# A change to a kernel

A Trainium2 kernel in Tile for eight cores. Each change is traced through the code before it is run; then its result is given, and at the end why.

## The inputs

From the reference program:

~~~python
kernel_name = 'mk_seq_preln_d1_jaxref_r8_a2981b'
_drawn_inputs = setup_float32
def setup_float32(seed: int=0):
    np.random.seed(seed)
    _w = jnp.asarray
    def _L0_attn_setup():
        import jax, jax.numpy as jnp
        import numpy as np
        D_K, D_MODEL, NUM_HEADS = (64, 128, 16)
        def _xavier(key, shape):
            fan_in, fan_out = (shape[-2], shape[-1])
            limit = float(np.sqrt(6.0 / (fan_in + fan_out)))
            return jax.random.uniform(key, shape, jnp.float32, -limit, limit)
        key = jax.random.key(0)
        kx, kq, kk, kv, ko = jax.random.split(key, 5)
        x = jax.random.normal(kx, (2, 256, D_MODEL), dtype=jnp.float32)
        w_q = _xavier(kq, (NUM_HEADS, D_MODEL, D_K))
        w_k = _xavier(kk, (NUM_HEADS, D_MODEL, D_K))
        w_v = _xavier(kv, (NUM_HEADS, D_MODEL, D_K))
        w_o = _xavier(ko, (NUM_HEADS * D_K, D_MODEL))
        return {'x': x, 'w_q': w_q, 'w_k': w_k, 'w_v': w_v, 'w_o': w_o}
    _L0_attn_in = _L0_attn_setup()
    def _L0_ffn_setup():
        import math
        import jax, jax.numpy as jnp
        import numpy as np
        B, S, D, F, E = (8, 256, 128, 512, 8)
        CAPACITY_FACTOR = 1.0
        key = jax.random.key(0)
        k1, k2, k3, k4 = jax.random.split(key, 4)
        x = jax.random.normal(k1, (B, S, D), dtype=jnp.float32)
        Wr = jax.random.normal(k2, (D, E), dtype=jnp.float32) * (1.0 / math.sqrt(D))
        W1 = jax.random.normal(k3, (E, D, F), dtype=jnp.float32) * (1.0 / math.sqrt(D))
        W2 = jax.random.normal(k4, (E, F, D), dtype=jnp.float32) * (1.0 / math.sqrt(F))
        return {'x': x, 'Wr': Wr, 'W1': W1, 'W2': W2}
    _L0_ffn_in = _L0_ffn_setup()
    _d = {'L0_attn_x': _L0_attn_in['x'], 'L0_attn_w_q': _L0_attn_in['w_q'], 'L0_attn_w_k': _L0_attn_in['w_k'], 'L0_attn_w_v': _L0_attn_in['w_v'], 'L0_attn_w_o': _L0_attn_in['w_o'], 'L0_ffn_Wr': _L0_ffn_in['Wr'], 'L0_ffn_W1': _L0_ffn_in['W1'], 'L0_ffn_W2': _L0_ffn_in['W2']}
    _x0 = _d['L0_attn_x']
    _d['L0_attn_x'] = jax.random.normal(jax.random.fold_in(jax.random.key(0), 1), (4, 1024, 128), dtype=_x0.dtype)
    del _x0
    return _d
def setup_float32(seed=0):
    import zlib
    import numpy as np
    out = dict(_drawn_inputs(seed))
    spreads = {}
    factors = {}
    for name, (base, spread) in spreads.items():
        noise = np.random.default_rng([zlib.crc32(name.encode()), seed]).standard_normal(out[name].shape)
        drawn = base * np.exp(spread * noise) if base else spread * noise
        out[name] = jnp.asarray(drawn.astype(out[name].dtype))
    for name, factor in factors.items():
        out[name] = (out[name] * factor).astype(out[name].dtype)
    return out
def setup_inputs():
    return {k: jnp.asarray(v).astype(jnp.bfloat16) for k, v in setup_float32(0).items()}
~~~

## The kernel

This version passes the check below. Parts that the changes do not touch are left out, as marked.

~~~python
import contextlib
import ml_dtypes
import numpy as np
import concourse.bass as bass
import concourse.tile as tile
from concourse import mybir
from concourse.libnrt import (
    PhysicalAddress,
    get_dma_mask_from_physical,
    logical_to_physical_core_id,
)
F32 = mybir.dt.float32
BF16 = mybir.dt.bfloat16
U32 = mybir.dt.uint32
ACTF = mybir.ActivationFunctionType
ALU = mybir.AluOpType
AX = mybir.AxisListType
POOL = mybir.EngineType.Pool
CHIP = [list(range(8))]
E_N = 8
S_BUFS, M_BUFS = 5, 3
CAP = 512.0
EPS = 1e-5
SHIFT, BIG, GATE = 20.0, 1e25, 12000.0
def input_shard_spec():
    return {"L0_attn_x": (("core_a", "core_b"), None, None)}
def route(arm, target_rank):
    rank = arm.logical % 8
    lg = arm.logical - rank + target_rank
    pd = logical_to_physical_core_id(lg, arm.node_id_4, trn_type="TRN2")
    pa = PhysicalAddress.from_phys(pd)
    mask = get_dma_mask_from_physical(arm.pa.phys, pd)
    return pa, mask
class Clocks:
    def __init__(self, m, s):
        self.pe = self.dve = self.act = 0
        self.m, self.s = [0] * m, [0] * s
        self.mi = self.si = self.none = 0
        self.exps_left = 64
        self.use_s = False
    def slot_free(self, kind):
        m = self.m[self.mi % len(self.m)]
        if kind == "any" and self.exps_left == 0:
            return min(m, self.s[self.si % len(self.s)])
        return m
    def do_task(self, start, cost, kind):
        self.pe = start + cost
        self.use_s = (
            kind == "any" and self.exps_left == 0
            and self.s[self.si % len(self.s)] < self.m[self.mi % len(self.m)]
        )
    def pick(self):
        if self.exps_left == 0 and self.act + 480 < self.dve + 598:
            return "act"
        return "dve"
    def hold(self):
        if self.use_s:
            ref = (self.s, self.si % len(self.s))
            self.si += 1
        else:
            ref = (self.m, self.mi % len(self.m))
            self.mi += 1
        ref[0][ref[1]] = 1e9
        return ref
    def release(self, ref, eng, cost):
        t = max(getattr(self, eng), self.pe + 200) + cost
        setattr(self, eng, t)
        ref[0][ref[1]] = t + 150
        return t + 150
    def evac(self, eng, cost):
        if eng == "none":
            t = self.pe + 200 + cost
            ref = self.hold()
            ref[0][ref[1]] = t
            return t
        return self.release(self.hold(), eng, cost)
    def qk_start(self, ready):
        n = len(self.s)
        f = [self.s[(self.si + i) % n] for i in range(4)]
        return max(self.pe, ready, f[0], f[1], max(f[2], f[3]) - 380)
    def do_qk(self, start, units=2):
        n = len(self.s)
        t = start + 110
        ends = []
        for _ in range(units):
            f = [(self.si + i) % n for i in range(2)]
            t = max(t, self.s[f[0]], self.s[f[1]]) + 264
            for k in f:
                self.act = max(self.act, t + 200) + 478
                self.s[k] = self.act + 150
            self.si += 2
            ends.append(self.act + 150)
            self.exps_left -= 1
        self.pe = t + 110
        return ends
def popcount(x):
    return bin(x).count("1")
def kernel(tc, ins, outs):
    nc = tc.nc
    x_in = ins["L0_attn_x"]
    wq_in, wk_in, wv_in = ins["L0_attn_w_q"], ins["L0_attn_w_k"], ins["L0_attn_w_v"]
    wo_in = ins["L0_attn_w_o"]
    wr_in, w1_in, w2_in = ins["L0_ffn_Wr"], ins["L0_ffn_W1"], ins["L0_ffn_W2"]
    out = outs[0]
    with (
        tc.sbuf_pool(name="const", bufs=1) as cp,
        tc.sbuf_pool(name="work", bufs=2) as wp,
        tc.sbuf_pool(name="exact", bufs=1) as fp,
        tc.psum_pool(name="psS", bufs=S_BUFS) as psS,
        tc.psum_pool(name="psM", bufs=M_BUFS) as psM,
    ):
        xt = cp.tile([128, 8, 128], BF16, name="xt")
        for hf, eng in ((0, nc.sync), (1, nc.scalar)):
            eng.dma_start(
                out=xt[:, 4 * hf:4 * hf + 4, :],
                in_=x_in[0, 512 * hf:512 * hf + 512, :].rearrange("(p j) d -> p j d", j=4),
            )
        nc.scalar.preload_act_table_set("natural_log_exp_and_others")
        spid = nc.sync.partition_id()
        spar = spid % 2
        wk = cp.tile([128, 8, 64], BF16, name="wk")
        wq = cp.tile([128, 8, 64], BF16, name="wq")
        wv = cp.tile([128, 8, 64], BF16, name="wv")
        for t, src in ((wk, wk_in), (wq, wq_in), (wv, wv_in)):
            nc.sync.dma_start(out=t[:], in_=src[bass.ds(spar * 8, 8), :, :].rearrange("h d k -> d h k"))
        wo = cp.tile([128, 4, 128], BF16, name="wo")
        nc.sync.dma_start(out=wo[:], in_=wo_in[bass.ds(spar * 512, 512), :].rearrange("(g p) d -> p g d", p=128))
        tri = np.zeros((8, 8, 5, 129), np.float32)
        tri[:, :, :4, :128] = np.tril(np.ones((8, 8), np.float32), -1)[:, :, None, None]
        tri[:, :, 4, 128] = 1.0
        tri = nc.inline_tensor(tri.reshape(8, 40, 129).astype(ml_dtypes.bfloat16), name="tri8")
        prevb = cp.tile([40, 129], BF16, name="prevb")
        nc.sync.dma_start(out=prevb[:], in_=tri[bass.ds(spid, 1), :, :].rearrange("o r m -> (o r) m"))
        wr = cp.tile([128, 8], BF16, name="wr")
        nc.sync.dma_start(out=wr[:], in_=wr_in[:, :])
        w1 = cp.tile([128, E_N, 512], BF16, name="w1")
        w2 = cp.tile([128, E_N, 4, 128], BF16, name="w2")
        for g in range(2):
            es = slice(4 * g, 4 * g + 4)
            nc.sync.dma_start(out=w1[:, es], in_=w1_in[es, :, :].rearrange("e d f -> d e f"))
            nc.sync.dma_start(out=w2[:, es], in_=w2_in[es, :, :].rearrange("e (p t) d -> p e t d", t=4))
        w1v = w1[:].rearrange("d e (p t) -> d e t p", t=4)
        wka = cp.tile([128, 16, 64], BF16, name="wka")
        wqa = cp.tile([128, 16, 64], BF16, name="wqa")
        wva = cp.tile([128, 16, 64], BF16, name="wva")
        for t, src in ((wka, wk_in), (wqa, wq_in), (wva, wv_in)):
            nc.sync.dma_start(out=t[:], in_=src[:, :, :].rearrange("h d k -> d h k"))
        woa = cp.tile([128, 8, 128], BF16, name="woa")
        nc.sync.dma_start(out=woa[:], in_=wo_in[:, :].rearrange("(g p) d -> p g d", p=128))
        ppar = nc.gpsimd.partition_id() % 2
        ident = cp.tile([128, 128], BF16, name="ident")
        nc.gpsimd.memset(ident[:], 1.0)
        nc.gpsimd.affine_select(
            out=ident[:], in_=ident[:], compare_op=ALU.is_equal, fill=0.0, base=0,
            pattern=[[-1, 128]], channel_multiplier=1,
        )
        vaug = [cp.tile([128, 8, 2, 65], BF16, name=f"vaug{i}") for i in range(4)]
        for v in vaug:
            nc.gpsimd.memset(v[:, :, :, 64:65], 1.0)
        lst = cp.tile([128, 128], BF16, name="lst")
        nc.gpsimd.memset(lst[:], 1.0)
        nc.gpsimd.affine_select(
            out=lst[:], in_=lst[:], compare_op=ALU.is_gt, fill=0.0, base=0,
            pattern=[[1, 128]], channel_multiplier=-1,
        )
        iota8 = cp.tile([128, 8], U32, name="iota8")
        nc.gpsimd.iota(iota8[:], pattern=[[1, 8]], base=0, channel_multiplier=0, allow_small_or_imprecise_dtypes=True)
        epst = cp.tile([128, 1], F32, name="epst")
        nc.vector.memset(epst[:], EPS)
        sel = cp.tile([128, 5, 128], BF16, name="sel")
# ... lines 171 to 174 left out
        def after(inst, name):
            tc.add_manual_dep(
                inst.ins, name,
                mybir.DependencyInfo(mybir.DependencyClass.NoSync, mybir.DependencyReason.SCHED_ONLY),
            )
        gate = cp.tile([128, 1], F32, name="gate")
        sq = cp.tile([128, 2], F32, name="sq")
        ones = cp.tile([128, 128], F32, name="ones")
        nc.gpsimd.memset(ones[:], 1.0)
        def weight_norm(i, w):
            junk = wp.tile([128, 8, 16], BF16, name="junk")
            i = nc.scalar.activation(junk[:], w[:, :, 0:64:4], ACTF.Square, accum_out=sq[:, i:i + 1])
            after(i, last["xn3"])
        def set_gate():
            n = mslot([128, 1], F32, "norm")
            for i in range(2):
                nc.tensor.matmul(n, lhsT=ones[:], rhs=sq[:, i:i + 1], start=(i == 0), stop=(i == 1))
            nc.vector.tensor_scalar(gate[:], n, 0.25 * GATE, None, op0=ALU.is_lt)
        sim = Clocks(M_BUFS, S_BUFS)
        psend = cp.tile([128, 4, 128], BF16, name="psend")
        precv = cp.tile([128, 4, 128], BF16, name="precv")
        cnt_send = cp.tile([5, 8], BF16, name="cnt_send")
        cnt_recv = cp.tile([40, 8], BF16, name="cnt_recv")
        osend = cp.tile([128, 4, 128], BF16, name="osend")
        orecvA = cp.tile([128, 8, 2, 128], BF16, name="orecvA")
        orecvB = cp.tile([128, 8, 2, 128], BF16, name="orecvB")
        cnt_send2 = cp.tile([5, 8], BF16, name="cnt_send2")
        cnt_recv2 = cp.tile([40, 8], BF16, name="cnt_recv2")
        osend2 = cp.tile([128, 4, 128], BF16, name="osend2")
        orecv2 = cp.tile([128, 8, 4, 128], BF16, name="orecv2")
        okn = cp.tile([1, 1], F32, name="okn")
        flag = cp.tile([1, 1], mybir.dt.int32, name="flag")
        nc.gpsimd.memset(orecvA[:], 0.0)
        nc.gpsimd.memset(orecvB[:], 0.0)
        def mslot(shape, dt, name):
            if sim.use_s:
                t = psS.tile([128, 4, 128], F32, name="S", tag="S")
                return t[:] if len(shape) == 3 and shape[1] == 4 else t[:, :shape[1], :]
            return psM.tile(shape, dt, name=name, tag="M")[:]
        xn = cp.tile([128, 8, 128], BF16, name="xn")
        xnTt = cp.tile([128, 2, 512], BF16, name="xnT")
        xnT = [xnTt[:, i, :] for i in range(2)]
        xnTo = cp.tile([128, 512], BF16, name="xnTo")
        bown = cp.tile([128, 4, 128], F32, name="bown")
        base = [cp.tile([128, 2, 128], F32, name=f"base{j}") for j in range(4)]
        lnt = []
        for hf in range(2):
            lnt.append([
                cp.tile(shp, F32, name=f"ln{hf}{i}") for i, shp in enumerate(([128, 4, 6], [128, 4, 2], [128, 4], [128, 4], [128, 4]))
            ])
        def ln1_stats(hf, js):
            st = lnt[hf][0]
            for j in js:
                nc.vector.bn_stats(st[:, j, :], xt[:, 4 * hf + j, :])
        def ln1_rstd(hf):
            st, mv, lnv, rstd, nb = lnt[hf]
            for j in range(4):
                nc.vector.bn_aggr(mv[:, j, :], st[:, j, :])
            nc.scalar.activation(lnv[:], mv[:, :, 1], ACTF.Ln, bias=epst[:])
            nc.scalar.activation(rstd[:], lnv[:], ACTF.Exp, scale=-0.5)
        def ln1_norm(hf, js):
            st, mv, lnv, rstd, nb = lnt[hf]
            if js[0] == 0:
                nc.vector.scalar_tensor_tensor(nb[:], mv[:, :, 0], -1.0, rstd[:], op0=ALU.mult, op1=ALU.mult)
# ... lines 239 to 247 left out
        def ln1_tp(hf):
            tp = mslot([128, 4, 128], BF16, "tp")
            for j in range(4):
                nc.tensor.transpose(tp[:, j, :], xn[:, 4 * hf + j, :], ident[:])
            nc.vector.tensor_copy(xnT[hf].rearrange("d (j p) -> d j p", j=4), tp)
        def ln1_base():
          for j in range(4):
            for hf in range(2):
                nc.gpsimd.tensor_tensor(base[j][:, hf], xt[:, 4 * hf + j], xn[:, 4 * hf + j], op=ALU.add)
        woc = cp.tile([128, 4, 128], BF16, name="woc")
        wom = cp.tile([128, 4], F32, name="wom")
        def centre_wo():
            i = nc.vector.tensor_reduce(wom[:], wo[:], axis=AX.X, op=ALU.add)
            after(i, last["part0"])
            nc.vector.tensor_scalar(wom[:], wom[:], 1.0 / 128, None, op0=ALU.mult)
            for g in range(4):
                i = nc.gpsimd.tensor_scalar(woc[:, g, :], wo[:, g, :], wom[:, g:g + 1], None, op0=ALU.subtract)
                after(i, last["pair0"])
        warm = cp.tile([128, 256], BF16, name="warm")
        nc.vector.memset(warm[:], 0.0)
        KT = [[cp.tile([128, 512], BF16, name=f"KT{i}_{c}") for c in range(2)] for i in range(4)]
        QT = [cp.tile([128, 2, 512], BF16, name=f"QT{i}") for i in range(4)]
        QL = [cp.tile([128, 2, 128], BF16, name=f"QL{i}") for i in range(4)]
        def hpw(w, hp):
            return w[:, 2 * hp:2 * hp + 2, :].rearrange("d h k -> d (h k)")
        def evac(eng, dst, src):
            if eng == "act":
                nc.scalar.copy(dst, src)
            else:
                nc.vector.tensor_copy(dst, src)
        def proj_kq(w, hp, dst, hf, eng="dve"):
            ps = mslot([128, 512], F32, "pj")
            nc.tensor.matmul(ps, lhsT=hpw(w, hp), rhs=xnT[hf], start=True, stop=True)
            if w is wk:
                nc.vector.tensor_scalar(dst, ps, gate[:], None, op0=ALU.mult)
            else:
                evac(eng, dst, ps)
        def proj_v(hp, hf, eng="dve"):
            ps = mslot([128, 4, 128], F32, "pv")
            for j in range(4):
                nc.tensor.matmul(
                    ps[:, j, :], lhsT=xnT[hf][:, 128 * j:128 * j + 128], rhs=hpw(wv, hp), start=True, stop=True
                )
            evac(eng, vaug[hp][:, 4 * hf:4 * hf + 4, :, 0:64], ps.rearrange("p j (h k) -> p j h k", h=2))
        def last_q(hp):
            nc.gpsimd.tensor_copy(QL[hp][:, 0, :], QT[hp][:, bass.ds(ppar, 1), 384:512].rearrange("p o c -> p (o c)"))
            nc.gpsimd.tensor_copy(QL[hp][:, 1, :], QT[hp][:, bass.ds(1 - ppar, 1), 384:512].rearrange("p o c -> p (o c)"))
        rdy = {}
        def proj_task(hp, parts):
            for kind, hf in parts:
                yield 0, 264
                if kind == "k":
                    proj_kq(wk, hp, KT[hp][hf][:], hf)
                elif kind == "q":
                    proj_kq(wq, hp, QT[hp][:, hf, :], hf)
                else:
                    proj_v(hp, hf)
                rdy[kind, hp, hf] = sim.evac("dve", 598)
                if kind == "q" and ("q", hp, 1 - hf) in rdy:
                    last_q(hp)
        zb = [cp.tile([128, 512], BF16, name=f"zb{i}") for i in range(8)]
        rcs = cp.tile([128, 8, 8], F32, name="rcs")
        def qcols(hp, qb):
            if qb % 4 == 3:
                return QL[hp][:, qb // 4, :]
            return QT[hp][:, qb // 4, 128 * (qb % 4):128 * (qb % 4) + 128]
        def qk(hp, qb, kh):
            q = qcols(hp, qb)
            p = wp.tile([128, 2, 4, 128], BF16, name="P", tag="P", bufs=12)
            s = [psS.tile([128, 4, 128], F32, name="S", tag="S") for _ in range(2)]
            for k in range(4):
                for i in range(2):
                    nc.tensor.matmul(
                        s[i][:, k, :], lhsT=KT[hp][kh][64 * i:64 * i + 64, 128 * k:128 * k + 128],
                        rhs=q[64 * i:64 * i + 64, :], start=True, stop=True,
                    )
            for i in range(2):
                e = nc.scalar.activation(p[:, i], s[i][:], ACTF.Exp, bias=-SHIFT, scale=0.125)
            last["exp"] = e.ins.name
            return p
        def pv_mms(o, hp, kh, p):
            for i in range(2):
                for k in range(4):
                    nc.tensor.matmul(
                        o[:, i, :], lhsT=p[:, i, k, :], rhs=vaug[hp][:, 4 * kh + k, i, :],
                        start=(kh == 0 and i == 0 and k == 0), stop=(kh == 1 and k == 3), skip_group_check=True,
                    )
        def pv_norm(o, hp, qb):
            rc = rcs[:, qb, 2 * hp:2 * hp + 2]
            nc.vector.reciprocal(rc, o[:, :, 64])
            i = nc.vector.tensor_tensor(
                zb[qb][:, 128 * hp:128 * hp + 128].rearrange("p (i k) -> p i k", i=2),
                o[:, :, 0:64], rc[:, :, None].to_broadcast([128, 2, 64]), op=ALU.mult,
            )
            last["pvn"] = i.ins.name
        oks = cp.tile([128, 8], F32, name="oks")
        okb = cp.tile([128, 8], BF16, name="okb")
        def in_range(dst, qb, also):
            sums = rcs[:, qb, :]
            t = wp.tile([128, 8], F32, name="rng")
            u = wp.tile([128, 8], F32, name="rng2")
            nc.gpsimd.tensor_scalar(t[:], sums, BIG, None, op0=ALU.is_le)
            nc.gpsimd.tensor_scalar(u[:], sums, 1.0 / BIG, None, op0=ALU.is_ge)
            nc.gpsimd.tensor_tensor(t[:], t[:], also, op=ALU.mult)
            nc.gpsimd.tensor_tensor(dst, t[:], u[:], op=ALU.mult)
        part = [cp.tile([128, 2, 128], F32, name=f"part{j}") for j in range(3)]
        OH = cp.tile([128, 4, 8], BF16, name="OH")
        hres = cp.tile([128, 4, 128], F32, name="hres")
        hpre = cp.tile([128, 4, 128], F32, name="hpre")
        ysb = [cp.tile([128, 128], F32, name=f"ysb{j}") for j in range(4)]
        zrdy = {}
        zT3 = cp.tile([128, 4, 128], BF16, name="zT3")
        hT3 = cp.tile([128, 128], BF16, name="hT3")
        hc = cp.tile([128, 2, 128], BF16, name="hc")
        def pre_last():
            st = wp.tile([128, 6], F32, name="st2")
            mv = wp.tile([128, 2], F32, name="mv2")
            hcf = cp.tile([128, 128], F32, name="hcf")
            nc.vector.bn_stats(st[:], hpre[:, 3, :])
            nc.vector.bn_aggr(mv[:], st[:])
            nc.gpsimd.tensor_tensor(hcf[:], hpre[:, 3, :], mv[:, 0:1].to_broadcast([128, 128]), op=ALU.subtract)
            nc.gpsimd.tensor_copy(hc[:, 0, :], hcf[:])
            nc.gpsimd.tensor_tensor(hc[:, 1, :], hcf[:], hc[:, 0, :], op=ALU.subtract)
        def z_attn(qb, then=None):
            yield max(zrdy[qb]), 264
            tp = mslot([128, 4, 128], BF16, "ztp")
            for g in range(4):
                nc.tensor.transpose(tp[:, g, :], zb[qb][:, 128 * g:128 * g + 128], ident[:])
            zT = wp.tile([128, 4, 128], BF16, name="zT")
            nc.vector.tensor_copy(zT[:], tp)
            r = sim.evac("dve", 331)
            yield r, 264
            a = mslot([128, 128], F32, "attn")
# ... lines 381 to 386 left out
            else:
                nc.vector.tensor_copy(psend[:, 3, :], a)
            r = sim.evac("dve", 200)
            if then is not None:
                then(r)
        def exact():
            pa = psM.tile([128, 4, 128], F32, name="fa", tag="M")[:]
            pb = psM.tile([128, 4, 128], F32, name="fb", tag="M")[:]
# ... lines 395 to 397 left out
            h2 = fp.tile([128, 128], BF16, name="fh2")
            ysbx = fp.tile([128, 4, 128], F32, name="fy")
            qT = fp.tile([64, 4, 128], BF16, name="fqT")
            kT = fp.tile([64, 2, 512], BF16, name="fkT")
            vt = fp.tile([128, 8, 64], BF16, name="fv")
            pr = fp.tile([128, 2, 512], BF16, name="fpr")
            pT = fp.tile([128, 8, 128], BF16, name="fpT")
            zt = fp.tile([128, 64, 64], BF16, name="fz")
            m2 = fp.tile([128, 2], F32, name="fm2")
            nm = fp.tile([128, 1], F32, name="fnm")
            s2 = fp.tile([128, 2], F32, name="fs2")
            rs = fp.tile([128, 1], F32, name="frs")
            at = lambda t, i: t[:, bass.ds(i, 1), :].rearrange("p o d -> p (o d)")
            def transposes(src):
                for k in range(8):
                    nc.tensor.matmul(ps[k // 4][:, k % 4, :], lhsT=src(k), rhs=ident[:], start=True, stop=True)
                for hf in range(2):
                    nc.vector.tensor_copy(pT[:, 4 * hf:4 * hf + 4, :], ps[hf])
            with tc.For_i(0, 16) as h:
                nc.tensor.matmul(fl(pa)[0:64], lhsT=at(wqa, h), rhs=xnTo[:], start=True, stop=True)
                nc.vector.tensor_copy(fl(qT[:]), fl(pa)[0:64])
# ... lines 419 to 426 left out
                nc.vector.tensor_copy(fl(vt[:]), fl(pa))
                with tc.For_i(0, 4) as j:
                    for hf in range(2):
                        nc.tensor.matmul(fl(ps[hf]), lhsT=at(qT, j), rhs=kT[:, hf, :], start=True, stop=True)
                        nc.vector.tensor_reduce(m2[:, hf:hf + 1], fl(ps[hf]), axis=AX.X, op=ALU.max)
                    nc.vector.tensor_scalar(nm[:], m2[:, 0:1], m2[:, 1:2], -0.125, op0=ALU.max, op1=ALU.mult)
                    for hf in range(2):
                        nc.scalar.activation(
# ... lines 435 to 444 left out
            h2Tf = fp.tile([128, 128], BF16, name="fh2T")
            ohf = fp.tile([128, 8], F32, name="fohf")
            hsf = fp.tile([128, 4, 128], BF16, name="fhs")
            with tc.For_i(0, 4) as j:
# ... lines 449 to 457 left out
                lgs = fp.tile([128, 8], F32, name="lgs")
# ... lines 459 to 462 left out
                nc.vector.memset(acc, 0.0)
                with tc.For_i(0, E_N) as e:
                    for t in range(4):
                        nc.tensor.matmul(
# ... lines 467 to 478 left out
            own = fp.tile([5, 8], BF16, name="fown")
# ... lines 480 to 485 left out
            kp = fp.tile([128, 4, 8], F32, name="fkp")
# ... lines 487 to 493 left out
        def fallback():
            n = mslot([128, 8], F32, "nok")
            nc.tensor.matmul(n[0:1, :], lhsT=prevb[:, 128:129], rhs=cnt_recv[:], start=True, stop=True)
            nc.vector.tensor_reduce(okn[:], n[0:1, :], axis=AX.X, op=ALU.min)
            nc.vector.tensor_scalar(flag[:], okn[:], 1023.5, None, op0=ALU.is_lt)
            val = nc.values_load(
                flag[0:1, 0:1], min_val=0, max_val=1,
                skip_runtime_bounds_check_because="the flag is the result of a comparison",
            )
            with tc.If(val != 0, preferred_fallthrough_block=True):
                exact()
        def ln_rstd(pool, h, behind=None):
            st = pool.tile([128, 6], F32, name="st2")
            mv = pool.tile([128, 2], F32, name="mv2")
            nc.vector.bn_stats(st[:], h)
            nc.vector.bn_aggr(mv[:], st[:])
            return mv[:, 0:1], rstd_of(pool, mv, behind)
        def rstd_of(pool, mv, behind=None):
            lnv = pool.tile([128, 1], F32, name="lnv2")
            rstd = pool.tile([128, 1], F32, name="rstd2")
            i = nc.scalar.activation(lnv[:], mv[:, 1:2], ACTF.Ln, bias=epst[:])
            if behind is not None:
                after(i, behind)
            nc.scalar.activation(rstd[:], lnv[:], ACTF.Exp, scale=-0.5)
            return rstd[:]
        def onehot(pool, j, lg, ohf):
            mx = pool.tile([128, 8], F32, name="mx")
            nc.vector.max(mx[:], lg)
            mi = pool.tile([128, 8], U32, name="mi")
            nc.vector.max_index(mi[:], mx[:], lg)
            blk = OH[:, j:j + 1, :] if isinstance(j, int) else OH[:, bass.ds(j, 1), :]
            blk = blk.rearrange("p o e -> p (o e)")
            nc.vector.tensor_tensor(blk, iota8[:], mi[:, 0:1].to_broadcast([128, 8]), op=ALU.is_equal)
            eng = nc.vector if pool is fp else nc.gpsimd
            eng.tensor_copy(ohf, blk)
            return mx[:, 0:1]
        def weight(pool, j, lg, mx, ohf, scale=None):
            nmx = pool.tile([128, 1], F32, name="nmx")
            nc.vector.tensor_scalar(nmx[:], mx, -1.0 if scale is None else scale, None if scale is None else -1.0,
                                    op0=ALU.mult, **({} if scale is None else {"op1": ALU.mult}))
            ex = pool.tile([128, 8], F32, name="ex")
            se = pool.tile([128, 1], F32, name="se")
# ... lines 536 to 539 left out
            pb = pool.tile([128, 1], F32, name="prob")
# ... lines 541 to 547 left out
        def moe(j, hready):
            yield hready - 300, 0, None
            i = nc.vector.tensor_tensor(hres[:, j, :], hpre[:, j, :], precv[:, j, :], op=ALU.add)
            after(i, last["pvn"])
            mean, rstd = ln_rstd(wp, hres[:, j, :], last["exp"])
            h2 = wp.tile([128, 128], BF16, name="h2")
            nc.vector.tensor_scalar(h2[:], hres[:, j, :], mean, rstd, op0=ALU.subtract, op1=ALU.mult)
            sim.act += 290 if sim.exps_left else 0
            yield max(hready + 2000, sim.act + 1700), 66
            tp = mslot([128, 128], BF16, "h2tp")
            nc.tensor.transpose(tp, h2[:], ident[:])
            h2T = wp.tile([128, 128], BF16, name="h2T", bufs=3)
            nc.vector.tensor_copy(h2T[:], tp)
            hT_ready = sim.evac("dve", 130)
            yield hT_ready, 30
            lg = mslot([128, 8], F32, "lg")
            nc.tensor.matmul(lg, lhsT=h2T[:], rhs=wr[:], start=True, stop=True)
            lgs = wp.tile([128, 8], F32, name="lgs")
            nc.vector.tensor_copy(lgs[:], lg)
            sim.evac("dve", 75)
            ohf = wp.tile([128, 8], F32, name="ohf", bufs=3)
            mx = onehot(wp, j, lgs[:], ohf[:])
            list(weight(wp, j, lgs[:], mx, ohf[:]))
            sim.dve += 400
            sim.act += 290
            if j == 2:
                last["h2T"], last["ohf"] = h2T, ohf
            else:
                add(30 + j, experts(j, h2T, hT_ready, ohf))
        def combine(j):
            nc.vector.scalar_tensor_tensor(
                osend[:, j, :], ysb[j][:], cf[:, j:j + 1], hres[:, j, :], op0=ALU.mult, op1=ALU.add
            )
        def experts(j, h2T, hT_ready, ohf):
            hs, hsr = {}, {}
            def up_mms(e, ps):
                for t in range(4):
                    nc.tensor.matmul(ps[:, t, :], lhsT=w1v[:, e, t, :], rhs=h2T[:], start=True, stop=True)
                hs[e] = wp.tile([128, 4, 128], BF16, name="hs", tag="hs", bufs=18)
            def up(e):
                ps = mslot([128, 4, 128], F32, "hT")
                up_mms(e, ps)
                eng = sim.pick()
                if eng == "act":
                    nc.scalar.activation(hs[e][:], ps, ACTF.Relu)
                else:
                    nc.vector.tensor_scalar(hs[e][:], ps, 0.0, None, op0=ALU.max)
                hsr[e] = sim.evac(eng, 598 if eng == "dve" else 480)
            def select(e, i, y):
                acc = ysb[j][:]
                if e + i == 0:
                    nc.vector.tensor_scalar(acc, y[:, 0, :], ohf[:, 0:1], None, op0=ALU.mult)
                else:
                    nc.vector.scalar_tensor_tensor(
                        acc, y[:, i, :], ohf[:, e + i:e + i + 1], acc, op0=ALU.mult, op1=ALU.add
                    )
            def down_mms(e, i, y):
                for t in range(4):
                    nc.tensor.matmul(
                        y[:, i, :], lhsT=hs[e + i][:, t, :], rhs=w2[:, e + i, t, :],
                        start=(t == 0), stop=(t == 3),
                    )
            def down(e):
                y = mslot([128, 2, 128], F32, "y")
                for i in range(2):
                    down_mms(e, i, y)
                for i in range(2):
                    select(e, i, y)
                sim.evac("dve", 526)
            last["rest"] = (up_mms, down_mms, select)
            last["hs1"] = hs
            order = ["u0", "u1", "u2", "d0", "u3", "u4", "d2", "u5", "u6"]
            if j == 0:
                order += ["d4", "u7", "d6"]
            for o in order:
                e = int(o[1])
                if o[0] == "u":
                    yield hT_ready, 264, "any"
                    up(e)
                else:
                    yield hsr[e + 1], 528, "any"
                    down(e)
        cf = cp.tile([128, 4], F32, name="cf")
        OHp = cp.tile([128, 4, 8], F32, name="OHp")
        bc = lambda ap, n: ap[:, None, :].to_broadcast([ap.shape[0], n, 8])
        def counts(cps, dst):
            for j in range(4):
                nc.tensor.matmul(cps, lhsT=sel[:, j, :], rhs=OH[:, j, :], start=(j == 0), stop=False)
            nc.tensor.matmul(cps, lhsT=sel[:, 4, :], rhs=okb[:], start=False, stop=True)
            nc.vector.tensor_copy(dst[:], cps[0:5, :])
        def ranks_own(rk):
            for j in range(4):
                nc.tensor.matmul(
                    rk, lhsT=lst[:], rhs=bc(OH[:, j, :], 4), start=(j == 0), stop=False, skip_group_check=True
                )
                if j < 3:
                    nc.tensor.matmul(
                        rk[:, j + 1:4, :], lhsT=ident[:], rhs=bc(OH[:, j, :], 3 - j),
                        start=False, stop=False, skip_group_check=True,
                    )
        def ranks_prev(rk, recv):
            nc.tensor.matmul(
                rk, lhsT=prevb[:, 0:128], rhs=bc(recv[:], 4), start=False, stop=True, skip_group_check=True
            )
        def tail(pair2, rest):
            pe, dve, act = nc.tensor, nc.vector, nc.scalar
            hm = wp.tile([128, 8, 128], BF16, name="hm")
            M = lambda shape, name, dt=F32: psM.tile(shape, dt, name=name, tag="M")[:]
            S = lambda: psS.tile([128, 4, 128], F32, name="S", tag="S")[:]
            hs = {}
            for _ in pair2:
                pass
            p0, p1 = P.pop((3, 3, 0)), P.pop((3, 3, 1))
            up1, down1, select1 = rest
            def attnT(g):
                pe.matmul(aT, lhsT=woc[:, g, :], rhs=zT3[:, g, :], start=(g == 0), stop=(g == 3), skip_group_check=True)
            def relu(h, u, eng):
                if eng == "act":
                    act.activation(h[:], u, ACTF.Relu)
                else:
                    dve.tensor_scalar(h[:], u, 0.0, None, op0=ALU.max)
            def up(j, e, eng="act"):
                u = S()
                for t in range(4):
                    pe.matmul(
                        u[:, t, :], lhsT=w1v[:, e, t, :], rhs=last["h2T"][:] if j == 2 else hm[:, e, :],
                        start=True, stop=True,
                    )
                hs[j, e] = wp.tile([128, 4, 128], BF16, name="hs", tag="hs", bufs=18)
                relu(hs[j, e], u, eng)
            ys = {}
            def down2(e):
                if e % 2 == 0:
                    ys[2] = M([128, 2, 128], "y")
                ys[2, e] = ys[2][:, e % 2, :]
                for t in range(4):
                    pe.matmul(ys[2, e], lhsT=hs[2, e][:, t, :], rhs=w2[:, e, t, :], start=(t == 0), stop=(t == 3))
            def down3(e):
                if e == 0:
                    ys[3] = M([128, 128], "y")
                for t in range(4):
                    pe.matmul(
                        ys[3], lhsT=hs[3, e][:, t, :], rhs=w2[:, e, t, :],
                        start=(e == 0 and t == 0), stop=(e == 7 and t == 3),
                    )
            def select2(e):
                w, acc = last["ohf"][:, e:e + 1], ysb[2][:]
                if e == 0:
                    dve.tensor_scalar(acc, ys[2, 0], w, None, op0=ALU.mult)
                else:
                    dve.scalar_tensor_tensor(acc, ys[2, e], w, acc, op0=ALU.mult, op1=ALU.add)
            def mask(half):
                m = S()
                for e in range(4):
                    pe.matmul(
                        m[:, e, :], lhsT=OH[:, 3, 4 * half + e:4 * half + e + 1].to_broadcast([128, 128]),
                        rhs=ident[:], start=True, stop=True,
                    )
                dve.tensor_tensor(
                    hm[:, 4 * half:4 * half + 4, :], m, hT3[:, None, :].to_broadcast([128, 4, 128]), op=ALU.mult
                )
            def keep(js):
                dve.scalar_tensor_tensor(kp[:, js, :], rk[:, js, :], CAP, OHp[:, js, :], op0=ALU.is_lt, op1=ALU.mult)
                dve.tensor_reduce(cf[:, js], kp[:, js, :], axis=AX.X, op=ALU.add)
# ... lines 712 to 720 left out
            for g in range(3):
                pe.transpose(tp[:, g, :], zb[3][:, 128 * g:128 * g + 128], ident[:])
            dve.tensor_copy(zT3[:, 0:3, :], tp[:, 0:3, :])
            pv_mms(o, 3, 1, p1)
# ... lines 725 to 732 left out
            for i in range(2):
                pe.matmul(aT, lhsT=hc[:, i, :], rhs=ident[:], start=False, stop=False, skip_group_check=True)
            tp = M([128, 128], "ztp", BF16)
            pe.transpose(tp, zb[3][:, 384:512], ident[:])
            dve.tensor_copy(zT3[:, 3, :], tp)
            select1(4, 1, y4)
# ... lines 739 to 744 left out
            lg = M([128, 8], "lg")
            pe.matmul(lg, lhsT=hT3[:], rhs=wr[:], start=True, stop=True)
            ohf = wp.tile([128, 8], F32, name="ohf", bufs=3)
            mx = onehot(wp, 3, lg, ohf[:])
            down2(0)
            down2(1)
            up(2, 3)
            lgs = wp.tile([128, 8], F32, name="lgs")
# ... lines 753 to 760 left out
            for g in range(4):
                pe.matmul(a, lhsT=zT3[:, g, :], rhs=wo[:, g, :], start=(g == 0), stop=(g == 3))
            dve.tensor_tensor(hres[:, 3, :], a, hpre[:, 3, :], op=ALU.add)
            mask(1)
            up(2, 5)
            select2(0)
            st = wp.tile([128, 6], F32, name="st2")
            mv = wp.tile([128, 2], F32, name="mv2")
            dve.bn_stats(st[:], hres[:, 3, :])
            select2(1)
            dve.bn_aggr(mv[:], st[:])
            down2(2)
            up(2, 6)
            rstd = rstd_of(wp, mv)
            down2(3)
            up(2, 7)
# ... lines 777 to 785 left out
            kp = cp.tile([128, 4, 8], F32, name="kp")
            keep(slice(0, 3))
            wts = weight(wp, 3, lgs[:], mx, ohf[:], rstd)
            next(wts)
            combine(0)
# ... lines 791 to 815 left out
        PA = 4
# ... lines 817 to 820 left out
        ) as cc:
            s_cnt, s_outA, s_outB, s_outC, s_cnt2, s_out2 = cc.sems[PA:PA + 6]
            def send_pair(j):
                n = None
                for arm in tc.SwitchCoreId([POOL], n=256):
                    rank = arm.logical % 8
                    pa, mask = route(arm, rank ^ 1)
                    n = popcount(mask) if n is None else n
                    assert n == popcount(mask)
                    cc.remote_dma(
                        precv[:, j, :], psend[:, j, :], remote_sem=cc.sems[j],
                        pid=pa.pnc, routing_id=pa.rid, dma_engine_mask=mask,
                    )
                cc.wait_inc(cc.sems[j], n, acquire=[precv[:]])
            def exchange_counts(recv, send, sem):
                inc = cc.remote_dma_broadcast_einops(
                    recv[:], send[:], remote_sem=sem, repeat="R p f -> S (R p) f"
                )
                cc.wait_inc(sem, inc, acquire=[recv[:]])
# ... lines 840 to 855 left out
            def store(js, src, rv):
                i = nc.sync.dma_start(out=ov[:, 0, js], in_=src[:, js, :])
                after(nc.sync.dma_start(out=ov[:, 1:8, js], in_=rv[:, 1:8]), i.ins.name)
            def gather(js, src, rv, sem):
                send(src[:, js, :], lambda r: rv[:, r], rv[:], sem)
                store(js, src, rv)
            tasks = []
            def add(prio, gen):
                try:
                    tasks.append([prio, gen, next(gen)])
                except StopIteration:
                    pass
                tasks.sort(key=lambda t: t[0])
            def pair_done(j):
                def go(r):
# ... lines 871 to 881 left out
                    add(22, moe(j, r + 1500))
                return go
            def last_pre(r):
                send_pair(3)
                nc.gpsimd.tensor_tensor(hpre[:, 3, :], bown[:, 3, :], precv[:, 3, :], op=ALU.add)
                pre_last()
            then = {4: pair_done(0), 5: pair_done(1), 6: pair_done(2), 7: last_pre}
            units = [(0, 0, 0), (0, 1, 0), (0, 2, 0), (0, 0, 1), (0, 1, 1), (0, 2, 1), (0, 4, 0), (0, 4, 1)]
            seq = [(1, (0, 4, 1)), (2, (0, 4)), (3, (0, 4)), (2, (1,)), (3, (1,))]
            seq += [(hp, (5,)) for hp in range(4)] + [(hp, (2,)) for hp in range(1, 4)]
            seq += [(hp, (qb,)) for qb in (6, 7, 3) for hp in range(4)]
            for hp, qbs in seq:
                for qb in qbs:
                    units += [(hp, qb, 0), (hp, qb, 1)]
            P, eprev = {}, {}
            with tc.manual_schedule(engines={mybir.EngineType.PE, mybir.EngineType.DVE}):
                wps = psS.tile([128, 4, 128], F32, name="S", tag="S")
                def keep_warm(n):
                    for _ in range(n):
                        nc.tensor.matmul(
                            wps[:, 0:2, :].rearrange("p a b -> p (a b)"), lhsT=warm[:, 0:128], rhs=warm[:],
                            start=True, stop=True,
                        )
# ... lines 905 to 919 left out
                ln1_norm(1, [0, 1, 2])
                rdy["k", 0, 0] = rdy["q", 0, 0] = 0
                ends = sim.do_qk(0, 3)
                for u in units[:2]:
                    P[u] = qk(*u)
                ln1_tp(1)
                P[units[2]] = qk(*units[2])
                for u, e in zip(units[:3], ends):
                    eprev[u] = e
                sim.pe += 220
                sim.mi += 5
            nc.gpsimd.tensor_scalar(oks[:], ones[:, 0:8], gate[:], None, op0=ALU.mult)
            ln1_base()
            stack = contextlib.ExitStack()
            stack.enter_context(tc.manual_schedule(engines={mybir.EngineType.PE}))
            if True:
                pend = []
                def unit_ready(u):
                    hp, qb, kh = u
                    k = [("k", hp, kh)] + [("q", hp, h) for h in ((0, 1) if qb % 4 == 3 else (qb // 4,))]
                    return max(rdy[x] if x in rdy else 1e12 for x in k)
                def pv_ready(hp):
                    return max(rdy.get(("v", hp, h), 1e12) for h in range(2))
                def pv_task(hp, qb, ready):
                    p0, p1 = P.pop((hp, qb, 0)), P.pop((hp, qb, 1))
                    yield max(ready[1], pv_ready(hp)), 528
                    o = mslot([128, 2, 65], F32, "O")
                    pv_mms(o, hp, 0, p0)
                    pv_mms(o, hp, 1, p1)
                    pv_norm(o, hp, qb)
                    zrdy.setdefault(qb, []).append(sim.evac("dve", 290))
                    n = len(zrdy[qb])
                    if qb != 3 and n == 4:
                        in_range(oks[:], qb, oks[:])
                        add(10 if qb == 7 else 20, z_attn(qb, then.get(qb)))
                sim.dve = sim.pe + 500
                add(5, proj_task(0, [("k", 1), ("q", 1)]))
                add(5.1, proj_task(1, [("k", 0), ("q", 0)]))
                add(5.2, proj_task(0, [("v", 0), ("v", 1)]))
                add(5.3, proj_task(1, [("k", 1), ("q", 1), ("v", 0), ("v", 1)]))
                for hp in range(2, 4):
                    add(5.4 + 2 * (hp - 2), proj_task(hp, [("k", 0), ("q", 0), ("k", 1), ("q", 1)]))
                    add(8 + 0.1 * hp, proj_task(hp, [("v", 0), ("v", 1)]))
                ui = 3
                while ui < len(units):
                    for it in list(pend):
                        if pv_ready(it[0]) < 1e12:
                            pend.remove(it)
                            add(7 if it[1] == 3 else 8, pv_task(*it))
                    best = None
                    if ui < len(units):
                        grp = units[ui:ui + (1 if ui == 3 else 2)]
                        st = sim.qk_start(max(unit_ready(u) for u in grp))
                        if st < 1e11:
                            best = (st, None)
                    if best is None or best[0] > sim.pe + 40:
                        for t in tasks:
                            r0 = t[2][0]() if callable(t[2][0]) else t[2][0]
                            st = max(sim.pe, r0, sim.slot_free(t[2][2] if len(t[2]) > 2 else "m"))
                            if best is None or (best[0] > sim.pe + 40 and st < best[0] - 40):
                                best = (st, t)
                    st, t = best
                    if t is None:
                        ends = sim.do_qk(st, len(grp))
                        for u, e in zip(grp, ends):
                            P[u] = qk(*u)
                            eprev[u] = e
                            if u[2] == 1:
                                pend.append((u[0], u[1], (eprev[u[0], u[1], 0], e)))
                        ui += len(grp)
                        if ui == len(units):
                            stack.close()
                    else:
                        hi = tc.high_priority() if t[0] in (7, 10, 23, 24, 25) else contextlib.nullcontext()
                        sim.do_task(st, t[2][1], t[2][2] if len(t[2]) > 2 else "m")
                        with hi:
                            try:
                                t[2] = next(t[1])
                            except StopIteration:
                                tasks.remove(t)
            for it in pend:
                if it[:2] != (3, 3):
                    add(8, pv_task(*it))
            pair2 = [t for t in tasks if t[1].__name__ == "pv_task"]
            if len(pair2) > 1:
                for t in pair2[:-1]:
                    tasks.remove(t)
                    for _ in t[1]:
                        pass
            while len(tasks) > 1:
                t = next(t for t in tasks if t is not pair2[-1])
                tasks.remove(t)
                for _ in t[1]:
                    pass
            with tc.manual_schedule(
                engines={mybir.EngineType.PE, mybir.EngineType.DVE, mybir.EngineType.Activation}
            ):
                tail(pair2[-1][1], last["rest"])
            fallback()
~~~

## The check

Each version is built for the chip and then run in the instruction-level simulator with its race detector on. The run must end, and the outputs must be finite and agree with the reference within bounds. A version can fail by a data race, a semaphore race, a deadlock, NaN or inf, wrong values, a read of memory that it has not written, or a refusal by the build. The simulator fills memory that was never written with NaN and refuses most reads of bytes that still belong to an earlier tile. Tile gives a tile its slot at its first write; tiles of one tag take their slots in the order in which the code first writes them, while other ready work may be reordered; a deadlock over slots is found when the kernel is built.

## Change 1, to the kernel above

~~~diff
--- before.py
+++ after.py
@@ -18,7 +18,7 @@
 POOL = mybir.EngineType.Pool
 CHIP = [list(range(8))]
 E_N = 8
-S_BUFS, M_BUFS = 5, 3
+S_BUFS, M_BUFS, GROUP = 6, 2, 3
 CAP = 512.0
 EPS = 1e-5
 SHIFT, BIG, GATE = 20.0, 1e25, 12000.0
@@ -74,10 +74,10 @@
             ref[0][ref[1]] = t
             return t
         return self.release(self.hold(), eng, cost)
-    def qk_start(self, ready):
+    def qk_start(self, ready, units):
         n = len(self.s)
-        f = [self.s[(self.si + i) % n] for i in range(4)]
-        return max(self.pe, ready, f[0], f[1], max(f[2], f[3]) - 380)
+        f = [self.s[(self.si + i) % n] for i in range(2 * units)]
+        return max(self.pe, ready, *(max(f[2 * i], f[2 * i + 1]) - (374 * i if i < 2 else 638) for i in range(units)))
     def do_qk(self, start, units=2):
         n = len(self.s)
         t = start + 110
@@ -106,9 +106,10 @@
         tc.sbuf_pool(name="const", bufs=1) as cp,
         tc.sbuf_pool(name="work", bufs=2) as wp,
         tc.sbuf_pool(name="exact", bufs=1) as fp,
-        tc.psum_pool(name="psS", bufs=S_BUFS) as psS,
-        tc.psum_pool(name="psM", bufs=M_BUFS) as psM,
     ):
+        pools = contextlib.ExitStack()
+        psS = pools.enter_context(tc.psum_pool(name="psS", bufs=S_BUFS))
+        psM = pools.enter_context(tc.psum_pool(name="psM", bufs=M_BUFS))
         xt = cp.tile([128, 8, 128], BF16, name="xt")
         for hf, eng in ((0, nc.sync), (1, nc.scalar)):
             eng.dma_start(
@@ -313,7 +314,7 @@
             return QT[hp][:, qb // 4, 128 * (qb % 4):128 * (qb % 4) + 128]
         def qk(hp, qb, kh):
             q = qcols(hp, qb)
-            p = wp.tile([128, 2, 4, 128], BF16, name="P", tag="P", bufs=12)
+            p = wp.tile([128, 2, 4, 128], BF16, name="P", tag="P", bufs=18)
             s = [psS.tile([128, 4, 128], F32, name="S", tag="S") for _ in range(2)]
             for k in range(4):
                 for i in range(2):
@@ -655,8 +656,12 @@
             M = lambda shape, name, dt=F32: psM.tile(shape, dt, name=name, tag="M")[:]
             S = lambda: psS.tile([128, 4, 128], F32, name="S", tag="S")[:]
             hs = {}
+            nonlocal psS, psM
             for _ in pair2:
                 pass
+            pools.close()
+            psS = pools.enter_context(tc.psum_pool(name="tailS", bufs=5))
+            psM = pools.enter_context(tc.psum_pool(name="tailM", bufs=3))
             p0, p1 = P.pop((3, 3, 0)), P.pop((3, 3, 1))
             up1, down1, select1 = rest
             def attnT(g):
@@ -968,8 +973,8 @@
                             add(7 if it[1] == 3 else 8, pv_task(*it))
                     best = None
                     if ui < len(units):
-                        grp = units[ui:ui + (1 if ui == 3 else 2)]
-                        st = sim.qk_start(max(unit_ready(u) for u in grp))
+                        grp = units[ui:ui + (2 if ui == 3 else GROUP)]
+                        st = sim.qk_start(max(unit_ready(u) for u in grp), len(grp))
                         if st < 1e11:
                             best = (st, None)
                     if best is None or best[0] > sim.pe + 40:
@@ -1016,3 +1021,4 @@
             ):
                 tail(pair2[-1][1], last["rest"])
             fallback()
+            pools.close()
~~~

### Trace

1. The diff, hunk by hunk.
 - Constants: S tag 5 to 6 slots, M tag 3 to 2, new `GROUP` = 3.
 - `qk_start` takes `units` and reads 2·units entries of `self.s`.
 - The PSUM pools move from the `with` into an `ExitStack` named `pools`.
 - Tag P goes from 12 to 18 slots of [128,2,4,128] bf16.
 - `tail` gains `nonlocal psS, psM`, closes `pools` after draining `pair2`, and opens `tailS` (5) and `tailM` (3).
 - The main loop takes groups of 3 (2 when `ui == 3`).
 - `pools.close()` follows `fallback()`.

2. PSUM space. The Trainium skill's PSUM page gives 8 banks of 2 KiB per partition. An S tile is 4·128·4 = 2048 B, one bank. The first phase holds 6 + 2 = 8 and the tail 5 + 3 = 8. The two sets are not open together, because `pools.close()` precedes both `enter_context` calls. The space fits.

3. SBUF space. P grows by 6·2048 = 12,288 B per partition. The printed `const` tiles come to about 114,000 B. The `work` tiles are P 36,864, hs 18,432, hm 4,096, zT 2,048 and small ones, about 63,500. The printed `exact` tiles are about 20,500. The sum is near 198,000 B against the roughly 208 KiB (212,992 B) usable by the SBUF page. Tiles on the left-out lines of `exact` cannot be added, so about 15,000 B remains for them.

4. Python scoping. Is `psM` used in `tail` before its `nonlocal`? The lambdas `M` and `S` stand above it, but the names are used inside the lambdas' own scopes, so the statement is legal. Both lambdas, `mslot` and `exact` look the name up when called, and therefore get the new pools after rebinding. The names belong to `kernel`, where `nonlocal` finds them.

5. Group arithmetic. There are 8 + 56 = 64 units. Three are issued in the preamble, `do_qk(0, 3)` leaving `exps_left` = 61. At `ui` = 3 two go, leaving 59 = 19·3 + 2. The middle groups index 6 entries of a 6-entry `self.s`, all distinct. The last slice has length 2, and `do_qk(st, len(grp))` receives that length; `exps_left` ends at 0 and `stack.close()` runs once, with `ui` = 64.

6. Can a group wait on a projection that never comes? `units[3:5]` is (0,0,1),(0,1,1), which needs k for hp 0, half 1: the first part of the task at priority 5. `unit_ready` gives 1e12 until then, so `best` stays None and a task is chosen. The third unit of a later group may belong to the next head, but its k and q are parts of tasks already in the list. The loop has something to pick at each such point.

7. S slots. In the preamble `wps` and the first two units take 5 of 6; the third unit needs one more than the sixth. Its second tile waits for a slot released by `wps` or by the first unit's exp, both independent of it. Later, three units take six tiles, each freed by an `activation` with `ACTF.Exp` that needs only its matmuls and a P slot. That moves the question to P.

8. P slots. PE order is fixed, so exps waiting for P while PE is stuck on S ahead of the PV would be a cycle. The first PV has priority 8, behind the k/q/v tasks of heads 0 and 1 (2+2+2+4), head 2's k/q (4) and head 3's k/q (4): 18 tasks. With two M slots one task's turn is 264+200+598+150 = 1212 ns, or 606 per task, close to DVE's 598. About 11 µs pass; at 956 ns of ACT per unit that is 11 to 12 units, plus the 3 issued first and up to 3 ahead: 14 to 18. Eighteen have P slots and three more can rest in S before PE blocks. Afterwards PV costs 528 on PE and 290 on DVE, so head 0 and 1's backlog shrinks before head 2's v tasks at 8.2. The count is an estimate, but the margin covers it.

9. M slots at 2. Does any task hold an M tile over a `yield`? `proj_task`, `pv_task`, `down` and `up` write and evacuate in one stretch; `z_attn` copies `tp` into `zT` before its second yield; `moe` copies `tp` into `h2T` and `lg` into `lgs`. Each tile's reader depends on earlier code only, `after(i, last["pvn"])` and `last["exp"]` included, since those name instructions already emitted. Parts of `z_attn` and `pair_done` are left out. `set_gate` takes one tile and reads it at once. No printed place needs a third.

10. The end of the main loop. `pair2[-1]` must exist. The group before last is (1,3,1),(2,3,0),(2,3,1). Both (1,3) and (2,3) enter `tasks` at the next pass. The final group's start depends on S slots of units (1,3,1) and (2,3,0), the latter less 374; (2,3)'s PV is ready only after (2,3,1), one unit later, so it is not preferred and remains. (3,3) stays in `pend` and in `P`, where `P.pop((3, 3, 0))` finds it. An extra (1,3) is drained by `pair2[:-1]`.

11. Stale pool choice. `use_s` needs `exps_left == 0` in `do_task`; the loop ends once that holds, so it stays False. Drained tasks and `fallback` take M tiles, `fallback` from `tailM`. `exact` likewise draws its `fa` and `fb` there, with three slots as in the earlier version.

12. The pool change. Is a tile of the old pools used after the close? The other tasks are drained first, `for _ in pair2` finishes (2,3), and `rest` holds functions and SBUF hs tiles. `o`, `aT`, `rk`, `y4` come on left-out lines, but the printed close stands before those lines. Bank 5 may pass from S to `tailM`: a PE write there must follow the old exp's read. Tile's releases depend on all accessors of the old tile, which orders it. The exps are emitted earlier and need nothing from the tail, so no cycle arises even where PE waits longer.

13. Values. PV start/stop flags, exps and masks are unchanged; only issue order moves. `last["rest"]` still comes from experts(1): both `moe` tasks share priority 22, and the drain runs in priority order.

14. Weighing. No printed line gives a fault. The riskiest new access is the tail's first PE write into a bank of a closed pool, closed by `pools.close()` after `for _ in pair2` and the tracked releases. Remaining doubt lies in the P-slot count and the hidden SBUF tiles. The forecast is a pass.

Verdict before the run: it passes the check (chance of passing: 77 in 100).

### Result

The version passed the check.

## Why change 1 passed

A near version deadlocked:

~~~text
concourse.bass_interp.DeadlockException: Deadlock detected!
Tile P_557 (needed by I-568, InstActivation from kernel.py::326) is waiting for a slot of tag 'P' (without tag= or offset=, a tile's tag is its name) of pool 'work' (bufs=12); all of that tag's slots are held by P_328, P_341, P_360, P_393, P_406, P_431, P_444, P_457, P_490, P_503, P_516, P_544.
Tile S_611 (needed by I-613, InstMatmult from kernel.py::321) is waiting for a slot of tag 'S' (without tag= or offset=, a tile's tag is its name) of pool 'psS' (bufs=6); all of that tag's slots are held by S_558, S_559, S_571, S_572, S_598, S_599.
[cut]
~~~

From that version to this one:

~~~diff
--- before.py
+++ after.py
@@ -315,5 +315,5 @@
         def qk(hp, qb, kh):
             q = qcols(hp, qb)
-            p = wp.tile([128, 2, 4, 128], BF16, name="P", tag="P", bufs=12)
+            p = wp.tile([128, 2, 4, 128], BF16, name="P", tag="P", bufs=18)
             s = [psS.tile([128, 4, 128], F32, name="S", tag="S") for _ in range(2)]
             for k in range(4):
~~~

The place most likely to break is the ring of P slots. Tile gives a slot at first write, so a unit's first `nc.scalar.activation(p[:, i], s[i][:], ACTF.Exp, ...)` needs a free P slot, and a P slot is freed only after `pv_mms` has read it. PE order is fixed by `manual_schedule`, and groups of three units let QK run further ahead of the PV tasks.

The near version, with `bufs=12`, shows the cycle. `P_557` waits while twelve P tiles are held. Its exp therefore cannot release its S tiles, and six S tiles are held, so `S_611`, needed by a matmul, finds no slot. The matmuls that would read the oldest P tiles likely stand behind that one in PE's order; the printed part of the message does not name them.

Six S slots hold three units, so with twelve P slots PE blocks on the unit that is sixteenth from the oldest unread P. `bufs=18` lets eighteen units keep their probabilities, with three more resting in S, before the first PV must be reached. That is the only line that differs. The message shows that a new tile waits while earlier tiles hold every slot of its tag; that a slot is given up only after the earlier tile's readers is how Tile releases a tile, after all its accessors. The other risk, reopening the PSUM pools, is held by `pools.close()` after `for _ in pair2` and by tracked releases.

On a chip. No chip run of this version is shown, and a pass in the simulator leaves that open.

The trace in hindsight. The forecast was right. Step 8 decided it: it named the cycle of exp, P, S and PE that the near version hit, and judged eighteen slots enough. Its length was an estimate of 14 to 18 units against 21; the pass settles that, and the hidden SBUF sum left open in step 3.

Step 7 holds: `wps` and two units take 5 slots, so the third unit's first tile takes the sixth and only its second tile waits.

Step 13 is false in "both `moe` tasks": `then` holds `pair_done` for 0, 1 and 2, so three `moe` tasks are added at priority 22. Its reason is also incomplete: `add` calls `next(gen)`, so `last["rest"]` is set when `moe(j)` adds `experts(j)`, and what matters is that `moe(1)` ends after `moe(0)`, in the loop or in the drain.

Step 8's "two M slots" pace and step 10's claim that (2,3) stays last rest on the `Clocks` model, not on a printed run. Step 9 and step 12 lean partly on left-out lines of `z_attn`, `pair_done` and `tail`.

To carry over. When a change lets QK units be issued in larger groups ahead of PV on a fixed PE order, count the units issued before the first PV against the P slots plus the units that the S slots can hold.
